# A change to a kernel

A Trainium2 kernel in Tile for eight cores. Each change is traced through the code before it is run; then its result is given, and at the end why.

## The inputs

From the reference program:

~~~python
kernel_name = 'mk_adj_resnorm_d1_adj_r2_68ea5c'
_drawn_inputs = setup_float32
def setup_float32(seed: int=0):
    np.random.seed(seed)
    _w = jnp.asarray
    def _rec_inputs():
        import jax
        import jax.numpy as jnp
        _gk = jax.random.key(0)
        x = -0.0005207 + 1.001 * jax.random.normal(jax.random.fold_in(_gk, 1), (4096, 128), jnp.float32)
        _a = jax.random.bernoulli(jax.random.fold_in(_gk, 2), 0.000976562, (4096, 4096))
        _a = jnp.logical_or(_a, jnp.eye(4096, dtype=bool))
        _af = _a.astype(jnp.float32)
        adj = _af
        return (x, adj)
    x, adj = _rec_inputs()
    def _L0_gnn_setup():
        import jax, jax.numpy as jnp
        import numpy as np
        N = 4096
        D_IN = 128
        D_OUT = 128
        key = jax.random.key(0)
        k_x, k_a, k_w, k_bias = jax.random.split(key, 4)
        x = jax.random.normal(k_x, (N, D_IN), dtype=jnp.float32)
        A_shape = jax.random.randint(k_a, (N, N), 0, 2).astype(jnp.float32)
        A_shape = A_shape.at[jnp.arange(N), jnp.arange(N)].set(1.0)
        lim = 1.0 / np.sqrt(D_IN)
        W = jax.random.uniform(k_w, (D_OUT, D_IN), jnp.float32, -lim, lim)
        bias = jax.random.uniform(k_bias, (D_OUT,), jnp.float32, -lim, lim)
        b = jnp.ones((1,), dtype=jnp.float32)
        return {'x': x, 'A_shape': A_shape, 'W': W, 'bias': bias, 'b': b}
    _L0_gnn_all = _L0_gnn_setup()
    _L0_gnn_in = {k: v for k, v in _L0_gnn_all.items() if k in ('W', 'bias', 'b')}
    del _L0_gnn_all
    return {'x': x, 'adj': adj, 'L0_gnn_W': _L0_gnn_in['W'], 'L0_gnn_bias': _L0_gnn_in['bias'], 'L0_gnn_b': _L0_gnn_in['b']}
def setup_float32(seed=0):
    import zlib
    import numpy as np
    out = dict(_drawn_inputs(seed))
    spreads = {}
    factors = {}
    for name, (base, spread) in spreads.items():
        noise = np.random.default_rng([zlib.crc32(name.encode()), seed]).standard_normal(out[name].shape)
        drawn = base * np.exp(spread * noise) if base else spread * noise
        out[name] = jnp.asarray(drawn.astype(out[name].dtype))
    for name, factor in factors.items():
        out[name] = (out[name] * factor).astype(out[name].dtype)
    return out
def setup_inputs():
    return {k: jnp.asarray(v).astype(jnp.bfloat16) for k, v in setup_float32(0).items()}
~~~

## The kernel

This version passes the check below.

~~~python
from contextlib import ExitStack
from concourse import bass, mybir
import concourse.masks as masks
from concourse.libnrt import PhysicalAddress, get_dma_mask_from_physical, logical_to_physical_core_id
F32 = mybir.dt.float32
BF = mybir.dt.bfloat16
ACT = mybir.ActivationFunctionType
ALU = mybir.AluOpType
N, D, P, B = 4096, 128, 128, 512
DW = D + 2
RAW = (1,)
POOL, SP = mybir.EngineType.Pool, mybir.EngineType.SP
def input_shard_spec():
    return {}
def _route(arm, rank):
    base = arm.logical - arm.logical % 8
    pa = PhysicalAddress.from_phys(logical_to_physical_core_id(base + rank, arm.node_id_4), node_id=arm.node_id_4)
    return pa
def _mask(src, dst):
    return get_dma_mask_from_physical(src.phys, dst.phys)
ORDER = """
S0 xc1 V0 R3 at4 xt3 xe3 R2 ta0 R4 tb0 S4 th4 ea0 xt2 va0 fa0 ex4 ha0 xe2 xt4 fb0 hb0 S1 eb0 th1 xe4 es0 e2_4 xc0
vb0 xc2 at5 e1_4 ex1 at1 e2_1 S2 et4 av4 th2 oj0 ex2 es4 oc0 X0 S5 et1 th5 oj4 e1_1 av1 es1 oc4 S3 ex5 at3 e2_2 xc3
th3 W0 oj1 et2 e2_5 S6 e1_5 ex3 X4 th6 at2 av5 ex6 oc1 es2 e2_3 oj2 e1_3 et3 oc2 es3 e2_6 S8 at6 xc4 th8 X2 oj3 et5
X1 oc3 av3 ok3 S7 es5 et6 od3 oj5 e1_2 W4 at7 es6 xb0 aw3 oc5 oj6 av2 X3 W1 e1_6 th7 ps0 W2 ex7 oc6 pq0 X5 av6 at8
e1_7 W3 ra1 ra0 av7 X6 wq0 aw2 aw6 ex8 aw4 e1_8 W5 ya0 pa0 ld0 ps1 we0 W6 pb0 aw1 aw5 pc0 pq1 rb1 pd0 aw8 rb0 pe0
yb0 pa1 pb1 pf0 rc0 pc1 pd1 qa0 qb0 pe1 mb1 pf1 rc1 qb1 sh0 qa1 sh1
""".split()
STEPS = [(1, 0), (2, 0), (3, 0), (4, 0), (1, 1), (2, 1), (3, 1), (0, 0), (0, 1)]
SENT = (1, 2, 3, 4)
EARLY = 1
def kernel(tc, ins, outs):
    nc = tc.nc
    x, adj, W, bias, b = ins["x"], ins["adj"], ins["L0_gnn_W"], ins["L0_gnn_bias"], ins["L0_gnn_b"]
    out = outs[0]
    pid = nc.sync.partition_id()
    off = [nc.sync.snap(((pid + k) % 8) * B) for k in range(5)]
    with (
        tc.sbuf_pool(name="const", bufs=1) as cp,
        tc.sbuf_pool(name="work", bufs=8) as wp,
        tc.psum_pool(name="ps_s", bufs=1) as ps_s,
        tc.psum_pool(name="ps_a", bufs=2) as ps_a,
        tc.psum_pool(name="ps_e", bufs=1) as ps_e,
        tc.psum_pool(name="ps_o", bufs=1) as ps_o,
        tc.manual_schedule(engines={mybir.EngineType.PE, mybir.EngineType.Activation, mybir.EngineType.DVE,
                                    mybir.EngineType.Pool, mybir.EngineType.SP}),
        ExitStack() as stack,
    ):
        bb = cp.tile([P, 1], BF, name="bb")
        wt = cp.tile([P, D], BF, name="wt")
        bias_b = cp.tile([P, D], BF, name="bias_b")
        xN = cp.tile([P, 4, DW], BF, name="xN")
        xq = {k: cp.tile([P, 4, D], BF, name=f"xq{k}") for k in range(5)}
        x1 = {k: cp.tile([P, 4, DW], BF, name=f"x1_{k}") for k in range(5)}
        xI = xq[0]
        xb = cp.tile([P, 4, D], BF, name="xb")
        aIJ = {k: cp.tile([P, 4, 256 if k == 4 else B], BF, name=f"aij{k}") for k in range(5)}
        aJI = {k: cp.tile([P, 4, 256 if k == 4 else B], BF, name=f"aji{k}") for k in (1, 2, 3, 4)}
        eps = cp.tile([P, 1], F32, name="eps")
        warm = cp.tile([P, B], BF, name="warm")
        idf = cp.tile([P, P], F32, name="idf")
        idb = cp.tile([P, P], BF, name="idb")
        bs = cp.tile([P, 1], F32, name="bs")
        rb = {k: cp.tile([P, 4 if k else 6], F32, name=f"rb{k}") for k in range(5)}
        def load_x(k):
            nc.sync.dma_start(out=xq[k][:].rearrange("p (a t) d -> p a (t d)", t=2),
                              in_=x[bass.ds(off[k], B), :].rearrange("(a p t) d -> p a (t d)", a=2, t=2))
        def load_ij(k):
            nc.sync.dma_start(
                out=aIJ[k][:],
                in_=adj[bass.ds(off[0], B), bass.ds(off[k], B)].rearrange("(t p) j -> p t j", p=P))
        def load_ij0(a):
            nc.sync.dma_start(
                out=aIJ[0][:, 2 * a:2 * a + 2],
                in_=adj[bass.ds(off[0] + 256 * a, 256), bass.ds(off[0], B)].rearrange("(t p) j -> p t j", p=P))
        def load_ji(k):
            for a in range(2):
                yield nc.sync.dma_start(
                    out=aJI[k][:, 2 * a:2 * a + 2],
                    in_=adj[bass.ds(off[k] + 256 * a, 256), bass.ds(off[0], B)].rearrange("(p t) j -> p t j", t=2))
        def load_x4():
            side = pid // 4
            off4.append(nc.sync.snap(off[4] + side * 256))
            off4.append(nc.sync.snap(off[4] + (1 - side) * 256))
            for a in range(2):
                nc.sync.dma_start(out=xq[4][:, 2 * a:2 * a + 2],
                                  in_=x[bass.ds(off4[a], 256), :].rearrange("(p t) d -> p t d", t=2))
        def load_ij4():
            for a in range(2):
                nc.sync.dma_start(
                    out=aIJ[4][:, 2 * a:2 * a + 2],
                    in_=adj[bass.ds(off[0] + 256 * a, 256), bass.ds(off4[a], 256)].rearrange("(t p) j -> p t j", p=P))
        def load_ji4():
            for a in range(2):
                nc.sync.dma_start(
                    out=aJI[4][:, 2 * a:2 * a + 2],
                    in_=adj[bass.ds(off4[a], 256), bass.ds(off[0] + 256 * a, 256)].rearrange("(p t) j -> p t j", t=2))
        off4 = []
        nc.scalar.preload_act_table(ACT.Sqrt)
        nc.scalar.dma_start(out=bb[:], in_=b[:].partition_broadcast(P))
        nc.gpsimd.memset(warm[:], 0.0)
        nc.gpsimd.memset(xN[:, :, D:DW], 1.0)
        for k in range(5):
            nc.gpsimd.memset(x1[k][:, :, D:DW], 1.0)
        nc.gpsimd.memset(eps[:], 1e-5)
        load_x(0)
        load_x(1)
        load_ij(1)
        load_x(2)
        load_x(3)
        load_x4()
        masks.make_identity(nc, idf[:])
        def warm_up(n):
            wps = ps_e.tile([P, B], F32, name="oj")
            for _ in range(n):
                nc.tensor.matmul(out=wps[:], lhsT=warm[:, 0:P], rhs=warm[:], start=True, stop=True)
        parts = [(k, a) for k in (1, 2, 3) for a in range(2)] + [(4, 0)]
        send = {p: cp.tile([P, 4 if p[0] == 4 else 2, DW], BF, name=f"send{p[0]}{p[1]}") for p in parts}
        recv = {p: cp.tile([P, 4 if p[0] == 4 else 2, DW], BF, name=f"recv{p[0]}{p[1]}") for p in parts}
        got = [cp.tile([P, 2, DW], BF, name=f"got{a}") for a in range(2)]
        def received(k, a):
            return recv[4, 0][:, 2 * a:2 * a + 2] if k == 4 else recv[k, a][:]
        every = cp.tile([P, 2, 8, 2 * D], BF, name="every")
        mine = cp.tile([P, 2, 2 * D], BF, name="mine")
        outv = out.rearrange("(r a p t) d -> p a r (t d)", r=8, a=2, t=2)
        cc = stack.enter_context(tc.collective(
            replica_groups=[list(range(8))],
            shared_outs=[rb[k][:] for k in (1, 2, 3, 4)] + [recv[p][:] for p in parts]
            + [every[:, 0], every[:, 1]], sems=13))
        warm_up(8)
        nc.vector.tensor_copy(out=idb[:], in_=idf[:])
        nc.vector.tensor_scalar(out=bs[:], in0=bb[:], scalar1=0.125, scalar2=None, op0=ALU.mult)
        ss = cp.tile([P, 4], F32, name="ss")
        nrm = cp.tile([P, 4], F32, name="nrm")
        rn = cp.tile([P, 4], F32, name="rn")
        junk = cp.tile([P, D], BF, name="junk")
        junk2 = cp.tile([P, 2, D], BF, name="junk2")
        xnI = cp.tile([P, 4, D], BF, name="xnI")
        xnq = {k: cp.tile([P, 4, D], BF, name=f"xnq{k}") for k in (1, 2, 3, 4) if k not in RAW}
        xnT = {k: cp.tile([P, 4, P], BF, name=f"xnT{k}") for k in range(1, 5)}
        ownT = cp.tile([P, B], BF, name="ownT")
        xnT[0] = ownT[:].rearrange("d (t q) -> d t q", q=P)
        wT = cp.tile([P, D], BF, name="wT")
        for t in (0, 1):
            nc.scalar.activation(out=junk[:], in_=xI[:, t], func=ACT.Square, accum_out=ss[:, t:t + 1])
            nc.vector.scalar_tensor_tensor(out=junk2[:, t], in0=xI[:, 2 + t], scalar=1.0, in1=xI[:, 2 + t],
                                           op0=ALU.mult, op1=ALU.mult, accum_out=ss[:, 2 + t:3 + t])
        nc.scalar.activation(out=nrm[:], in_=ss[:], func=ACT.Sqrt)
        nc.scalar.preload_act_table_set("exp_and_others")
        def raw_t(k, pool, tag):
            pt = pool.tile([P, 4, P], BF, name=tag)
            for t in range(4):
                nc.tensor.transpose(out=pt[:, t], in_=xq[k][:, t], identity=idb[:])
            return pt
        pt = {1: raw_t(1, ps_e, "oj")}
        T = {}
        def transposed_adj(n):
            k, half = STEPS[n]
            early = EARLY and STEPS[n] == (1, 1)
            T["at", n] = at = (ps_e if early else ps_a).tile([P, 8, P], BF, name="oj" if early else "at")
            for c in range(8):
                jt, it = (2 * half + c // 4, c % 4) if 1 <= k <= 3 else (c // 2, 2 * half + c % 2)
                if k == 4:
                    it = 2 * (c // 4) + c % 2
                col = 0 if k == 4 else 256 * (jt // 2)
                src = aIJ[k][:, it, col:col + 256].rearrange("p (q t) -> p t q", t=2)[:, jt % 2]
                nc.tensor.transpose(out=at[:, c], in_=src, identity=idb[:])
        nc.vector.reciprocal(out=rn[:], in_=nrm[:])
        pt0 = ps_a.tile([P, 4, P], BF, name="at")
        for t in range(4):
            nc.vector.tensor_scalar(out=xnI[:, t], in0=xI[:, t], scalar1=rn[:, t:t + 1], scalar2=None, op0=ALU.mult)
            nc.tensor.transpose(out=pt0[:, t], in_=xnI[:, t], identity=idb[:])
        nc.vector.tensor_copy(out=xnT[1][:], in_=pt[1][:])
        transposed_adj(0)
        nc.vector.tensor_copy(out=ownT[:].rearrange("d (t q) -> d t q", q=P), in_=pt0[:])
        nc.gpsimd.tensor_scalar(out=rb[0][:, 4:6], in0=rn[:, 0:2], scalar1=bs[:, 0:1], scalar2=None, op0=ALU.mult)
        ready = nc.gpsimd.tensor_scalar(out=rb[0][:, 0:4], in0=rn[:], scalar1=bs[:, 0:1], scalar2=None, op0=ALU.mult)
        for arm in tc.SwitchCoreId([POOL], n=128):
            for k in (1, 2, 3, 4):
                dst = _route(arm, (arm.logical - k) % 8)
                lo = 2 * (((arm.logical - k) % 8) // 4) if k == 4 else 0
                cc.remote_dma(rb[k][:], rb[0][:, lo:lo + 4], remote_sem=cc.sems[8 + k], pid=dst.pnc,
                              routing_id=dst.rid, dma_engine_mask=_mask(arm.pa, dst))
        for d in load_ji(1):
            tc.add_manual_dep(d.ins, ready.ins.name,
                              mybir.DependencyInfo(mybir.DependencyClass.Sync, mybir.DependencyReason.DATA),
                              reason="the sends go ahead of these loads")
        load_ij(2)
        nc.sync.dma_start(out=xN[:, :, 0:D], in_=x[bass.ds(off[0], B), :].rearrange("(t p) d -> p t d", p=P))
        list(load_ji(2))
        load_ij(3)
        list(load_ji(3))
        load_ij4()
        load_ji4()
        load_ij0(0)
        load_ij0(1)
        nc.sync.dma_start(out=wt[:], in_=W[:, :])
        nc.sync.dma_start(out=bias_b[:], in_=bias[:].partition_broadcast(P))
        def op_V(_):
            for arm in tc.SwitchCoreId([POOL], n=128):
                for k in (1, 2, 3, 4):
                    src = _route(arm, (arm.logical + k) % 8)
                    cc.wait_inc(cc.sems[8 + k], _mask(src, arm.pa).bit_count(), acquire=[rb[k][:]])
        def op_R(k):
            nc.gpsimd.tensor_tensor(out=xnq[k][:], in0=xq[k][:],
                                    in1=rb[k][:].unsqueeze(2).to_broadcast([P, 4, D]), op=ALU.mult)
        def op_xc(k):
            nc.gpsimd.tensor_copy(out=x1[k][:, :, 0:D], in_=xq[k][:])
        def op_xb(_):
            nc.gpsimd.tensor_tensor(out=xb[:], in0=xI[:], in1=bias_b[:].unsqueeze(1).to_broadcast([P, 4, D]),
                                    op=ALU.add)
        acc = [ps_o.tile([P, 2, DW], F32, name=f"acc{a}") for a in range(2)]
        first = [True, True]
        def accumulate(a, t, lhsT, rhs):
            nc.tensor.matmul(out=acc[a][:, t], lhsT=lhsT, rhs=rhs, start=first[a], stop=True, skip_group_check=True)
            first[a] = False
        def sym(k):
            return 1 <= k <= 3
        own_nat = ownT[:].rearrange("d (a t q) -> d a q t", a=2, t=2)
        def op_S(n):
            k, half = STEPS[n]
            s = ps_s.tile([P, 2, B], F32, name="s")
            T["s", n] = [s[:, 0], ps_e.tile([P, B], F32, name="et")[:]] if n == 0 else s
            for h in range(2):
                bank = T["s", n][h] if n == 0 else s[:, h]
                if sym(k):
                    nc.tensor.matmul(out=bank, lhsT=xnT[k][:, 2 * half + h], rhs=own_nat, start=True, stop=True)
                    continue
                for j in range(2):
                    nc.tensor.matmul(out=bank[:, j * 256:j * 256 + 256], lhsT=xnT[k][:, 2 * h + j],
                                     rhs=own_nat[:, h if k == 4 else half], start=(j == 0), stop=True,
                                     skip_group_check=True)
        def half_step(h):
            k, half = STEPS[0]
            tt = wp.tile([P, B], F32, name="tth")
            c = 2 * half + h
            nc.scalar.activation(out=tt[:], in_=T["s", 0][h], func=ACT.Tanh, scale=rb[k][:, c:c + 1])
            if h == 0:
                T["g", 0] = wp.tile([P, 2, B], BF, name="g")
            nc.scalar.activation(out=T["g", 0][:, h], in_=tt[:], func=ACT.Exp, scale=8.0)
        def half_e1(h):
            if h == 0:
                T["e1", 0] = wp.tile([P, 2 * B], BF, name="e1")
            nc.vector.tensor_tensor(out=T["e1", 0][:, h * B:(h + 1) * B], in0=T["g", 0][:, h],
                                    in1=T["at", 0][:, 4 * h:4 * h + 4].rearrange("p c q -> p (c q)"), op=ALU.mult)
        def half_av(h):
            k, half = STEPS[0]
            e1 = T["e1", 0][:].rearrange("p (c q t) -> p c t q", q=P, t=2)
            for a in range(2):
                for t in range(2):
                    accumulate(a, t, e1[:, 2 * h + a, t], x1[k][:, 2 * half + h])
        def half_e2(h):
            k, half = STEPS[0]
            if h == 0:
                T["e2", 0] = wp.tile([P, 2, B], BF, name="e2")
            nc.vector.tensor_tensor(out=T["e2", 0][:, h], in0=T["g", 0][:, h], in1=aJI[k][:, 2 * half + h],
                                    op=ALU.mult)
        def half_et(h):
            if h == 0:
                T["et", 0] = ps_e.tile([P, 2, 4, P], BF, name="et")
            for it in range(4):
                nc.tensor.transpose(out=T["et", 0][:, h, it], in_=T["e2", 0][:, h, it * P:(it + 1) * P],
                                    identity=idb[:])
        def op_th(n):
            k, half = STEPS[n]
            s = T.pop(("s", n))
            T["tt", n] = tt = wp.tile([P, 2, B], F32, name="tt")
            if k in RAW:
                for h in range(2):
                    c = 2 * half + h
                    nc.scalar.activation(out=tt[:, h], in_=s[:, h], func=ACT.Tanh, scale=rb[k][:, c:c + 1])
            else:
                nc.scalar.activation(out=tt[:], in_=s[:], func=ACT.Tanh, scale=1.0 if k else bs[:, 0:1])
        def op_ex(n):
            tt = T.pop(("tt", n))
            T["g", n] = g = wp.tile([P, 2, B], BF, name="g")
            nc.scalar.activation(out=g[:], in_=tt[:], func=ACT.Exp, scale=8.0)
        def op_e1_(n):
            at = T.pop(("at", n))
            T["e1", n] = e1 = wp.tile([P, 2 * B], BF, name="e1")
            nc.vector.tensor_tensor(out=e1[:], in0=T["g", n][:].rearrange("p h q -> p (h q)"),
                                    in1=at[:].rearrange("p c q -> p (c q)"), op=ALU.mult)
        def first_use(n, a):
            k, half = STEPS[n]
            e1 = T["e1", n][:].rearrange("p (c q t) -> p c t q", q=P, t=2)
            for c in range(4 if k == 0 else 2):
                jt, col = (2 * half + c, 2 * c + a) if sym(k) else (c, c)
                if k == 4:
                    jt = col = 2 * a + c
                for t in range(2):
                    accumulate(a, t, e1[:, col, t], x1[k][:, jt])
        def op_av(n):
            first_use(n, 0)
        def op_aw(n):
            first_use(n, 1)
        def op_e2_(n):
            k, half = STEPS[n]
            T["e2", n] = e2 = wp.tile([P, 2, B], BF, name="e2")
            adj_ji = aJI[k][:].rearrange("p (a t) i -> p a (t i)", a=2) if k == 4 else aJI[k][:, 2 * half:2 * half + 2]
            nc.vector.tensor_tensor(out=e2[:], in0=T["g", n][:], in1=adj_ji, op=ALU.mult)
        def op_et(n):
            e2 = T.pop(("e2", n))
            T["et", n] = et = ps_e.tile([P, 2, 4, P], BF, name="et")
            for h in range(2):
                for it in range(4):
                    nc.tensor.transpose(out=et[:, h, it], in_=e2[:, h, it * P:(it + 1) * P], identity=idb[:])
        def op_es(n):
            et = T.pop(("et", n))
            T["ets", n] = ets = wp.tile([P, 2, 4, P], BF, name="ets")
            nc.vector.tensor_copy(out=ets[:].rearrange("p h t q -> p (h t q)").bitcast(F32),
                                  in_=et[:].rearrange("p h t q -> p (h t q)").bitcast(F32))
        def op_oj(n):
            if STEPS[n][0] == 4:
                return quadrant_oj(n, 0)
            ets = T.pop(("ets", n))
            T["oj", n] = oj = ps_e.tile([P, 2, DW], F32, name="oj")
            for h in range(2):
                for it in range(4):
                    nc.tensor.matmul(out=oj[:, h], lhsT=ets[:, h, it], rhs=xN[:, it],
                                     start=(h == 0 and it == 0), stop=True, skip_group_check=True)
        def quadrant_oj(n, a):
            T["oj", n] = oj = ps_e.tile([P, 2, DW], F32, name="oj")
            for h in range(2):
                for it in range(2):
                    nc.tensor.matmul(out=oj[:, h], lhsT=T["ets", n][:, a, 2 * h + it], rhs=xN[:, 2 * a + it],
                                     start=(h == 0 and it == 0), stop=True, skip_group_check=True)
        def op_oc(n, h=0):
            nc.vector.tensor_copy(out=send[STEPS[n]][:, 2 * h:2 * h + 2], in_=T.pop(("oj", n))[:])
        def op_xt(k):
            T["xt", k] = pt = ps_a.tile([P, 4, P], BF, name="at")
            for q in range(4):
                nc.tensor.transpose(out=pt[:, q], in_=(xq if k in RAW else xnq)[k][:, q], identity=idb[:])
        def op_xe(k):
            nc.vector.tensor_copy(out=xnT[k][:, 0:4], in_=T.pop(("xt", k))[:])
        def op_wq(_):
            T["wq"] = pt = ps_a.tile([P, P], BF, name="at")
            nc.tensor.transpose(out=pt[:], in_=wt[:], identity=idb[:])
        def op_we(_):
            nc.vector.tensor_copy(out=wT[:], in_=T.pop("wq")[:])
        y = []
        def prefill(a):
            if a == 0:
                t = ps_e.tile([P, 2, D], F32, name="et")
                y.append([t[:, 0], t[:, 1]])
                nc.tensor.matmul(out=t[:].rearrange("p q d -> p (q d)"), lhsT=idb[:],
                                 rhs=xb[:, 0:2].rearrange("p q d -> p (q d)"), start=True, stop=True,
                                 skip_group_check=True)
                return
            y.append([ps_e.tile([P, D], F32, name="oj")[:], ps_s.tile([P, D], F32, name="s")[:]])
            for q in range(2):
                nc.tensor.matmul(out=y[1][q], lhsT=idb[:], rhs=xb[:, 2 + q], start=True, stop=True,
                                 skip_group_check=True)
        rs = cp.tile([P, 2, 2], F32, name="rs")
        st = cp.tile([P, 4, 6], F32, name="st")
        mv = cp.tile([P, 4, 2], F32, name="mv")
        ve = cp.tile([P, 2, 2], F32, name="ve")
        rstd = cp.tile([P, 2, 2], F32, name="rstd")
        nb = cp.tile([P, 2, 2], F32, name="nb")
        def op_pa(a):
            nc.vector.reciprocal(out=rs[:, a], in_=acc[a][:, :, D])
            T["u", a] = u = wp.tile([P, 2, D], BF, name="u")
            nc.vector.tensor_tensor(out=u[:], in0=acc[a][:, :, 0:D],
                                    in1=rs[:, a].unsqueeze(2).to_broadcast([P, 2, D]), op=ALU.mult)
        def op_pb(a):
            T["up", a] = up = ps_a.tile([P, 2, P], BF, name="at")
            for q in range(2):
                nc.tensor.transpose(out=up[:, q], in_=T["u", a][:, q], identity=idb[:])
        def op_pc(a):
            T["uT", a] = uT = wp.tile([P, 2, P], BF, name="uT")
            nc.vector.tensor_copy(out=uT[:], in_=T["up", a][:])
        def op_pd(a):
            for q in range(2):
                nc.tensor.matmul(out=y[a][q], lhsT=T["uT", a][:, q], rhs=wT[:], start=False,
                                 stop=True, skip_group_check=True)
        def op_pe(a):
            for q in range(2):
                nc.vector.bn_stats(out=st[:, 2 * a + q], in_=y[a][q])
            for q in range(2):
                nc.vector.bn_aggr(out=mv[:, 2 * a + q], in_=st[:, 2 * a + q])
        def op_ld(_):
            nc.scalar.preload_act_table(ACT.Sqrt)
        def op_pf(a):
            nc.scalar.activation(out=ve[:, a], in_=mv[:, 2 * a:2 * a + 2, 1], func=ACT.Sqrt, bias=eps[:])
        def recip_std(a):
            nc.vector.reciprocal(out=rstd[:, a], in_=ve[:, a])
            if a == 0:
                nc.vector.scalar_tensor_tensor(out=nb[:, a], in0=mv[:, 2 * a:2 * a + 2, 0], scalar=-1.0,
                                               in1=rstd[:, a], op0=ALU.mult, op1=ALU.mult)
        yc = cp.tile([P, D], F32, name="yc")
        def centre():
            nc.vector.tensor_scalar(out=yc[:], in0=y[1][1], scalar1=mv[:, 3, 0:1], scalar2=None, op0=ALU.subtract)
        def norm(a, q):
            to = mine[:, a, q * D:(q + 1) * D]
            if a == 1 and q == 0:
                nc.vector.tensor_scalar(out=to, in0=y[a][q], scalar1=mv[:, 2 * a + q, 0:1],
                                        scalar2=rstd[:, a, q:q + 1], op0=ALU.subtract, op1=ALU.mult)
            elif a == 1:
                nc.scalar.activation(out=to, in_=yc[:], func=ACT.Copy, scale=rstd[:, a, q:q + 1])
            else:
                nc.scalar.activation(out=to, in_=y[a][q], func=ACT.Identity, scale=rstd[:, a, q:q + 1],
                                     bias=nb[:, a, q:q + 1])
        def op_X(n):
            p = STEPS[n]
            sem = cc.sems[parts.index(p)]
            for arm in tc.SwitchCoreId([POOL], n=128):
                rk = arm.logical % 8
                dst = _route(arm, (rk + p[0]) % 8)
                pieces = [(recv[p][:], send[p][:])]
                if p[0] == 4:
                    g = rk // 4
                    pieces = [(recv[p][:, 2 * (h ^ g):2 * (h ^ g) + 2], send[p][:, 2 * h:2 * h + 2]) for h in range(2)]
                for to, src in pieces:
                    cc.remote_dma(to, src, remote_sem=sem, pid=dst.pnc, routing_id=dst.rid,
                                  dma_engine_mask=_mask(arm.pa, dst))
        def op_W(n):
            p = STEPS[n]
            for arm in tc.SwitchCoreId([POOL], n=128):
                src = _route(arm, (arm.logical - p[0]) % 8)
                cc.wait_inc(cc.sems[parts.index(p)], _mask(src, arm.pa).bit_count() * (2 if p[0] == 4 else 1),
                            acquire=[recv[p][:]])
        def add_on_pool(a, i):
            nc.gpsimd.tensor_tensor(out=got[a][:], in0=received(SENT[0], a) if i == 1 else got[a][:],
                                    in1=received(SENT[i], a), op=ALU.add)
        def add_recv(i, a):
            src = received(SENT[3], a) if i else got[a][:]
            for t in range(2):
                accumulate(a, t, idb[:], src[:, t])
        def ship(a):
            for arm in tc.SwitchCoreId([POOL, SP], n=128):
                rk = arm.logical % 8
                if rk:
                    dst = _route(arm, 0)
                    cc.remote_dma(every[:, a, rk], mine[:, a], remote_sem=cc.sems[7 + a],
                                  pid=dst.pnc, routing_id=dst.rid, dma_engine_mask=_mask(arm.pa, dst))
                else:
                    tot = sum(_mask(_route(arm, s), arm.pa).bit_count() for s in range(1, 8))
                    cc.wait_inc(cc.sems[7 + a], tot, acquire=[every[:, a]])
                    nc.sync.dma_start(out=outv[:, a, 0], in_=mine[:, a])
                    nc.sync.dma_start(out=outv[:, a, 1:8], in_=every[:, a, 1:8])
        fns = dict(va=lambda _: half_av(0), vb=lambda _: half_av(1), ta=lambda _: half_step(0), tb=lambda _: half_step(1), ea=lambda _: half_e1(0),
                   eb=lambda _: half_e1(1), fa=lambda _: half_e2(0), fb=lambda _: half_e2(1),
                   ha=lambda _: half_et(0), hb=lambda _: half_et(1), mb=lambda _: centre(),
                   S=op_S, rc=recip_std, qa=lambda a: norm(a, 0), qb=lambda a: norm(a, 1), sh=ship, th=op_th, ex=op_ex, at=transposed_adj, e1_=op_e1_, av=op_av, aw=op_aw, e2_=op_e2_, et=op_et,
                   es=op_es, oj=op_oj, oc=op_oc, xt=op_xt, xe=op_xe, X=op_X, W=op_W, ps=lambda a: add_on_pool(a, 1), pq=lambda a: add_on_pool(a, 2), pr=lambda a: add_on_pool(a, 3), xb=op_xb,
                   ok=lambda n: quadrant_oj(n, 1), od=lambda n: op_oc(n, 1),
                   ra=lambda k: add_recv(k, 0), rb=lambda k: add_recv(k, 1), ya=prefill,
                   yb=lambda _: prefill(1), pa=op_pa, pb=op_pb, pc=op_pc, pd=op_pd, pe=op_pe, pf=op_pf,
                   ld=op_ld, xc=op_xc, R=op_R, V=op_V, wq=op_wq, we=op_we)
        for tok in ORDER:
            cut = -1
            fns[tok[:cut]](int(tok[cut:]))
~~~

## The check

Each version is built for the chip and then run in the instruction-level simulator with its race detector on. The run must end, and the outputs must be finite and agree with the reference within bounds. A version can fail by a data race, a semaphore race, a deadlock, NaN or inf, wrong values, a read of memory that it has not written, or a refusal by the build. The simulator fills memory that was never written with NaN and refuses most reads of bytes that still belong to an earlier tile. Tile gives a tile its slot at its first write; tiles of one tag take their slots in the order in which the code first writes them, while other ready work may be reordered; a deadlock over slots is found when the kernel is built.

## Change 1, to the kernel above

~~~diff
--- before.py
+++ after.py
@@ -19,12 +19,12 @@
 def _mask(src, dst):
     return get_dma_mask_from_physical(src.phys, dst.phys)
 ORDER = """
-S0 xc1 V0 R3 at4 xt3 xe3 R2 ta0 R4 tb0 S4 th4 ea0 xt2 va0 fa0 ex4 ha0 xe2 xt4 fb0 hb0 S1 eb0 th1 xe4 es0 e2_4 xc0
-vb0 xc2 at5 e1_4 ex1 at1 e2_1 S2 et4 av4 th2 oj0 ex2 es4 oc0 X0 S5 et1 th5 oj4 e1_1 av1 es1 oc4 S3 ex5 at3 e2_2 xc3
-th3 W0 oj1 et2 e2_5 S6 e1_5 ex3 X4 th6 at2 av5 ex6 oc1 es2 e2_3 oj2 e1_3 et3 oc2 es3 e2_6 S8 at6 xc4 th8 X2 oj3 et5
-X1 oc3 av3 ok3 S7 es5 et6 od3 oj5 e1_2 W4 at7 es6 xb0 aw3 oc5 oj6 av2 X3 W1 e1_6 th7 ps0 W2 ex7 oc6 pq0 X5 av6 at8
-e1_7 W3 ra1 ra0 av7 X6 wq0 aw2 aw6 ex8 aw4 e1_8 W5 ya0 pa0 ld0 ps1 we0 W6 pb0 aw1 aw5 pc0 pq1 rb1 pd0 aw8 rb0 pe0
-yb0 pa1 pb1 pf0 rc0 pc1 pd1 qa0 qb0 pe1 mb1 pf1 rc1 qb1 sh0 qa1 sh1
+S0 at4 xc1 S4 V0 ta0 tb0 R2 R3 xt2 R4 ea0 fa0 xe2 va0 fb0 ha0 th4 eb0 xt3 hb0 xe3 xt4 S1 xc4 ex4 xc2 es0 xe4 at1 at5
+e1_4 vb0 th1 e2_4 ex1 av4 S2 et4 th2 e2_1 es4 oj0 oc0 aw4 S3 e1_1 et1 oj4 X0 xb0 ex2 e2_2 es1 th3 at2 S5 ex3 oc4
+e1_2 xc3 et2 es2 W0 oj1 th5 oc1 at3 ex5 S6 e2_3 e1_5 oj2 et3 th6 oc2 es3 e2_5 ex6 at6 S7 oj3 X1 aw2 X4 et5 av5 oc3
+xc0 th7 e2_6 es5 ok3 X2 S8 W1 od3 ex7 th8 et6 X3 oj5 ps0 e1_3 es6 av2 at7 W2 oc5 pq0 ya0 e1_7 oj6 X5 av3 av1 wq0 av7
+oc6 ra0 W3 e1_6 ra1 av6 we0 at8 pa0 X6 aw6 ex8 aw3 pb0 rb1 aw1 e1_8 ld0 aw5 W5 pc0 W4 pd0 aw8 ps1 pe0 W6 pq1 rb0 pa1
+pf0 yb0 pb1 rc0 pc1 qa0 pd1 pe1 qb0 mb1 pf1 sh0 rc1 qb1 qa1 sh1
 """.split()
 STEPS = [(1, 0), (2, 0), (3, 0), (4, 0), (1, 1), (2, 1), (3, 1), (0, 0), (0, 1)]
 SENT = (1, 2, 3, 4)
~~~

### Trace

1. The diff has one hunk: the body of `ORDER`. No tile, tag, shape, semaphore or helper is edited. What moves is the trace order of helpers on PE, ACT, DVE and Pool. That touches the rotation of PSUM tags `s` (one slot, two banks), `at` (two slots), `oj` and `et` (one bank each), the `acc` groups, the `X`/`W` exchanges and the tail. `sh0` now precedes `rc1`.

2. Are any tokens lost? `av` has 4, 5, 2, 3, 1, 7, 6; `aw` has 4, 2, 6, 3, 1, 5, 8; `va0` and `vb0` cover step 0. `X0`-`X6`, `W0`-`W6`, `S0`-`S8`, `xc0`-`xc4` and `R2`-`R4` are all present. Nothing is dropped or doubled.

3. Tag `s`. The start reads `S0 at4 xc1 S4 V0 ta0 tb0`, so `S4` is written in code before `ta0` reads `s[:, 0]` of `S0`. Is that a cycle? `S4` on PE waits for `ta0` on ACT. `ta0` needs the `S0` matmul (earlier on PE) and `rb[1]` from `V0`. `V0` is on Pool behind only `xc1` and the early sends, and its switch is `tc.SwitchCoreId([POOL], n=128)`, so it names no PE work. `ta0` needs no PE instruction after `S4`, so PE stalls and is then released. Later: th4 S1, th1 S2, th2 S3, th3 S5, th5 S6, th6 S7, th7 S8, th8 yb0, each reader first.

4. Tag `at`. `pt0` takes A and `at0` takes B. `at4` is the early case and goes to `oj`. `xt2` takes A after the `ownT` copy; `xe2` frees it for `xt3`; `eb0` frees B; `xe3` and `xe4` free room for `at1` and `at5`. `at2` follows `e1_1`, `at3` follows `e1_2`, `at6` follows `e1_5`, `at7` follows `e1_3`, `wq0` follows `e1_7`, and `at8` follows `e1_6` and `we0`. `pb0` and `pb1` also find a slot. No first write waits on a later DVE instruction that needs it.

5. Tag `oj`: pt1, at4 (freed by `e1_4`), then oj0/oc0, oj4/oc4, oj1/oc1, oj2/oc2, oj3/oc3, ok3/od3, oj5/oc5, oj6/oc6, yb0. Tag `et`: S0's second bank is freed by `tb0` before `ha0`; then es0 et4 es4 et1 es1 et2 es2 et3 es3 et5 es5 et6 es6 ya0. Each alternates properly.

6. Could DVE and PE order interlock in the middle? DVE runs es1, oc4, e1_2, es2, oc1, e2_3, e1_5, oc2, es3. PE runs et1, oj4, at2, S5, et2, oj1, at3, S6, oj2, et3, at6, S7, oj3. `es2` needs `et2`, which needs `es1` and `e2_2`; `oj2` needs `oc1` and `es2`; `es3` needs `et3`, which needs `e2_3`. Every edge points backwards.

7. Work tiles: `e1` and `g` are each made nine times in eight slots. The ninth, at step 8, reuses step 0's, last read by `vb0` and by `eb0`/`fb0`. This closes.

8. Operands before reads: `xc1` before `va0`, `xc2` before `av1` and `av5`, `xc3` before `aw2`, `xc4` before `av3`, `xc0` before `av7`. `R2`-`R4` precede their `xt`. `xb0` precedes `ya0`; `we0` precedes `pd0`.

9. Accumulation: is `first[a]` still consumed by the right matmul? `va0` is the first accumulator token for both halves, and bank bits are cleared only there. The Trainium skill's PSUM page says later matmuls without the flag add where bits are set and overwrite where clear, so column group t=1 starts cleanly. `pa0` follows all eight local a=0 uses, `ra0` and `ra1`; `pa1` follows all a=1 uses, `rb1` and `rb0`.

10. Exchanges. Pool: X0, W0, X1, X4, X2, W1, X3, ps0, W2, pq0, X5, W3, X6, W5, W4, ps1, W6, pq1. Each X follows its `oc`, with X3 after `od3`. Each W follows its own X on every core, so waits resolve by induction. `ps0` needs W0 and W1; `pq0` W2; `ra1` and `rb1` W3; `ps1` W4 and W5; `pq1` W6. X6 needs `oj6`, which PE issues before `ra0` and `ra1`. Swapping W5 and W4 is harmless: `cc.sems[parts.index(p)]` differs.

11. Tail: `yb0` precedes `pd1`; `rc0` gives `nb` and `rstd` before `qa0`; `ex8` precedes `ld0`, before `pf0`. `sh0` follows `qb0` and reads `mine[:, 0]`; `qb1` and `qa1` later write `mine[:, 1]`, disjoint. Core 0's Pool wait in `sh0` needs other cores' `sh0` only.

12. No fault is found. The riskiest access is `S4` writing `s` ahead of `ta0` in code; `in_=T["s", 0][h]` with `scale=rb[k][:, c:c + 1]` depends on nothing PE issues later, so it closes unless the builder treats the Pool switch as a fence for PE. The forecast is a pass.

Verdict before the run: it passes the check (chance of passing: 77 in 100).

### Result

The version passed the check.

## Why change 1 passed

A near version read memory that it had not written, or went out of bounds:

~~~text
concourse.bass_interp.WorkerFailure: Worker process crashed during simulation: 1 (exit code 1), 2 (exit code 1), 3 (exit code 1), 4 (exit code 1), 5 (exit code 1), 6 (exit code 1), 7 (exit code 1)
Worker 1 raised RuntimeError: Attempt to read data for sbuf tensor rb1_146 (id: 36) accessed memory that's uninitialized
(The other workers' errors are in this exception's `raised`, and on stderr.)
~~~

From that version to this one:

~~~diff
--- before.py
+++ after.py
@@ -20,5 +20,5 @@
     return get_dma_mask_from_physical(src.phys, dst.phys)
 ORDER = """
-S0 ta0 at4 tb0 xc1 S4 V0 R2 R3 xt2 R4 ea0 fa0 xe2 va0 fb0 ha0 th4 eb0 xt3 hb0 xe3 xt4 S1 xc4 ex4 xc2 es0 xe4 at1 at5
+S0 at4 xc1 S4 V0 ta0 tb0 R2 R3 xt2 R4 ea0 fa0 xe2 va0 fb0 ha0 th4 eb0 xt3 hb0 xe3 xt4 S1 xc4 ex4 xc2 es0 xe4 at1 at5
 e1_4 vb0 th1 e2_4 ex1 av4 S2 et4 th2 e2_1 es4 oj0 oc0 aw4 S3 e1_1 et1 oj4 X0 xb0 ex2 e2_2 es1 th3 at2 S5 ex3 oc4
 e1_2 xc3 et2 es2 W0 oj1 th5 oc1 at3 ex5 S6 e2_3 e1_5 oj2 et3 th6 oc2 es3 e2_5 ex6 at6 S7 oj3 X1 aw2 X4 et5 av5 oc3
~~~

The easiest place to break is the first read of `rb[1]`. Peers fill that buffer by `cc.remote_dma(rb[k][:], ...)`, so no local instruction writes it. The only local tie is `op_V`: `cc.wait_inc(cc.sems[8 + k], ..., acquire=[rb[k][:]])`. By the settled tool facts this executes nothing and holds no engine; it makes later reads and writes of `rb[k]` on this core wait for the count. A reader placed ahead of it in the code does not wait for that count.

The changed `ORDER` begins `S0 at4 xc1 S4 V0 ta0 tb0`. Both `half_step` calls, which use `scale=rb[k][:, c:c + 1]` with k = 1, come after `V0` and therefore wait. `R2`, `R3` and `R4` follow it too, as does `th4`, the only other reader of `rb[1]`.

The near version began `S0 ta0 at4 tb0 xc1 S4 V0`, with both readers ahead of the declaration. Its message, `rb1_146` "accessed memory that's uninitialized", names that buffer. The reader is likely `ta0`, the first of the two; the message does not name it. The deciding rule comes from the tool facts and the code, not from a skill page.

Writing `S4` ahead of `ta0` is harmless: the single `s` slot makes PE wait, and `ta0` needs nothing that PE issues later.

On a chip. No chip run of this version is shown, and a pass in the simulator leaves that open.

The trace in hindsight. The forecast was right. Step 3 came nearest, with "`rb[1]` from `V0`", but used it only against a PE cycle. Step 8 lists operands before reads and omits `rb[1]`, and step 12 ranks `S4` riskiest instead of `V0` before `ta0`.

Step 3 is false in "behind only `xc1` and the early sends": the printed code also puts the `gpsimd` memsets and two `tensor_scalar` writes of `rb[0]` before `V0`. None needs later PE work.

Step 5's list for `oj` is incomplete: the `warm_up` tile `wps` takes that slot before `pt1`. It has no reader, so nothing changes.

Step 11 is false in "Core 0's Pool wait in `sh0`": that `wait_inc` holds no engine; the `every` store issued on `nc.sync` waits.

The pass settles, in the simulator, step 12's doubt about the Pool switch acting as a fence for PE.

To carry over. When tokens of a hand-written order move around a `wait_inc` with `acquire=`, check that every reader of each acquired buffer still comes after it in the code, because the call orders only later accesses.
